# A change to a kernel

A Trainium2 kernel in Tile for eight cores. Each change is traced through the code before it is run; then its result is given, and at the end why.

## The inputs

From the reference program:

~~~python
kernel_name = 'mk_prb_d1_jaxref_r8_336b27'
_drawn_inputs = setup_float32
def setup_float32(seed: int=0):
    np.random.seed(seed)
    _w = jnp.asarray
    def _L0_attn_setup():
        import jax, jax.numpy as jnp
        import numpy as np
        EPS = 1e-06
        def _rmsnorm(x, scale):
            var = jnp.mean(jnp.square(x), axis=-1, keepdims=True)
            return x * jax.lax.rsqrt(var + EPS) * scale
        key = jax.random.key(0)
        ks = jax.random.split(key, 6)
        B, S, D, H, Dh = (2, 256, 128, 16, 64)
        x = jax.random.normal(ks[0], (B, S, D), dtype=jnp.float32)
        norm_scale = jnp.ones((D,), dtype=jnp.float32)
        wq = jax.random.normal(ks[1], (D, H, Dh), dtype=jnp.float32) / np.sqrt(D)
        wk = jax.random.normal(ks[2], (D, H, Dh), dtype=jnp.float32) / np.sqrt(D)
        wv = jax.random.normal(ks[3], (D, H, Dh), dtype=jnp.float32) / np.sqrt(D)
        w_out = jax.random.normal(ks[4], (H, Dh, D), dtype=jnp.float32) / np.sqrt(H * Dh)
        b_out = jnp.zeros((D,), dtype=jnp.float32)
        return {'x': x, 'norm_scale': norm_scale, 'wq': wq, 'wk': wk, 'wv': wv, 'w_out': w_out, 'b_out': b_out}
    _L0_attn_in = _L0_attn_setup()
    def _L0_ffn_setup():
        import jax, jax.numpy as jnp
        import numpy as np
        EMB, HID, E, TOPK = (128, 512, 8, 2)
        key = jax.random.key(0)
        ks = jax.random.split(key, 10)
        s = 0.02
        return {'x': jax.random.normal(ks[0], (4, 256, EMB), jnp.float32), 'rw1': s * jax.random.normal(ks[1], (EMB, HID), jnp.float32), 'rb1': jnp.zeros((HID,), jnp.float32), 'rw2': s * jax.random.normal(ks[2], (HID, E), jnp.float32), 'rb2': jnp.zeros((E,), jnp.float32), 'w1': s * jax.random.normal(ks[3], (E, EMB, HID), jnp.float32), 'b1': jnp.zeros((E, HID), jnp.float32), 'w2': s * jax.random.normal(ks[4], (E, HID, EMB), jnp.float32), 'b2': jnp.zeros((E, EMB), jnp.float32)}
    _L0_ffn_in = _L0_ffn_setup()
    _d = {'L0_attn_x': _L0_attn_in['x'], 'L0_attn_norm_scale': _L0_attn_in['norm_scale'], 'L0_attn_wq': _L0_attn_in['wq'], 'L0_attn_wk': _L0_attn_in['wk'], 'L0_attn_wv': _L0_attn_in['wv'], 'L0_attn_w_out': _L0_attn_in['w_out'], 'L0_attn_b_out': _L0_attn_in['b_out'], 'L0_ffn_rw1': _L0_ffn_in['rw1'], 'L0_ffn_rb1': _L0_ffn_in['rb1'], 'L0_ffn_rw2': _L0_ffn_in['rw2'], 'L0_ffn_rb2': _L0_ffn_in['rb2'], 'L0_ffn_w1': _L0_ffn_in['w1'], 'L0_ffn_b1': _L0_ffn_in['b1'], 'L0_ffn_w2': _L0_ffn_in['w2'], 'L0_ffn_b2': _L0_ffn_in['b2']}
    _x0 = _d['L0_attn_x']
    _d['L0_attn_x'] = jax.random.normal(jax.random.fold_in(jax.random.key(0), 1), (16, 512, 128), dtype=_x0.dtype)
    del _x0
    return _d
def setup_float32(seed=0):
    import zlib
    import numpy as np
    out = dict(_drawn_inputs(seed))
    spreads = {'L0_attn_norm_scale': (1.0, 0.2),
     'L0_attn_b_out': (0.0, 0.1),
     'L0_ffn_rb1': (0.0, 0.277),
     'L0_ffn_rb2': (0.0, 0.1),
     'L0_ffn_b1': (0.0, 0.46),
     'L0_ffn_b2': (0.0, 0.1)}
    factors = {}
    for name, (base, spread) in spreads.items():
        noise = np.random.default_rng([zlib.crc32(name.encode()), seed]).standard_normal(out[name].shape)
        drawn = base * np.exp(spread * noise) if base else spread * noise
        out[name] = jnp.asarray(drawn.astype(out[name].dtype))
    for name, factor in factors.items():
        out[name] = (out[name] * factor).astype(out[name].dtype)
    return out
def setup_inputs():
    return {k: jnp.asarray(v).astype(jnp.bfloat16) for k, v in setup_float32(0).items()}
~~~

## The kernel

This version passes the check below.

~~~python
import numpy as np
import ml_dtypes
import concourse.bass as bass
from concourse import mybir
from concourse.kernels.custom_comms.mesh import tile_mesh_allgather_device
F32 = mybir.dt.float32
BF = mybir.dt.bfloat16
ACT = mybir.ActivationFunctionType
ALU = mybir.AluOpType
AX = mybir.AxisListType
GROUP = [list(range(8))]
def input_shard_spec():
    return {"L0_attn_x": (("core_a", "core_b", "hbm"), None, None)}
def const_table():
    ident = np.eye(128, dtype=np.float32)
    e = np.zeros((128, 2, 32), np.float32)
    e[:, 0, 0] = 1
    e[:, 1, 1] = 1
    sel = np.zeros((128, 4, 128), np.float32)
    for u in range(4):
        for a in range(2):
            sel[(u // 2) * 4 + 2 * (u % 2) + a, u, 64 * a:64 * a + 64] = 1
    io = np.zeros((128, 8), np.float32)
    io[:] = np.arange(8)
    ones = np.ones((128, 128), np.float32)
    return np.concatenate([ident, e.reshape(128, -1), sel.reshape(128, -1), io, ones], 1).astype(ml_dtypes.bfloat16)
def kernel(tc, ins, outs):
    nc = tc.nc
    out = outs[0]
    x = ins["L0_attn_x"]
    ct = const_table()
    ctab = nc.inline_tensor(ct, name="ctab")
    from contextlib import ExitStack
    with ExitStack() as st:
        cp = st.enter_context(tc.sbuf_pool(name="consts", bufs=1))
        wk_ = st.enter_context(tc.sbuf_pool(name="work", bufs=2))
        pp = st.enter_context(tc.sbuf_pool(name="probs", bufs=4))
        ps = st.enter_context(tc.psum_pool(name="psS", bufs=2))
        pa = st.enter_context(tc.psum_pool(name="psA", bufs=4))
        def acc(shape=(128, 512), dt=F32):
            return pa.tile(list(shape), dt, tag="acc", name="acc")
        xs = cp.tile([128, 2, 4, 128], BF, name="xs")
        for b in range(2):
            nc.sync.dma_start(out=xs[:, b], in_=x[b].rearrange("(p j) d -> p j d", j=4))
        C = cp.tile([128, ct.shape[1]], BF, name="C")
        nc.scalar.dma_start(out=C[:], in_=ctab[:, :])
        ident = C[:, 0:128]
        E2 = C[:, 128:192].rearrange("p (i m) -> p i m", i=2)
        SEL = C[:, 192:704].rearrange("p (u m) -> p u m", u=4)
        IO8 = C[:, 704:712]
        ONES = C[:, 712:840]
        wq = cp.tile([128, 1024], BF, name="wq")
        wk = cp.tile([128, 1024], BF, name="wk")
        wv = cp.tile([128, 1024], BF, name="wv")
        nsc = cp.tile([128, 1], BF, name="nsc")
        nc.scalar.dma_start(out=nsc[:], in_=ins["L0_attn_norm_scale"].rearrange("(p o) -> p o", o=1))
        nc.sync.dma_start(out=wq[:], in_=ins["L0_attn_wq"].rearrange("d h e -> d (h e)"))
        nc.scalar.dma_start(out=wk[:], in_=ins["L0_attn_wk"].rearrange("d h e -> d (h e)"))
        nc.sync.dma_start(out=wv[:], in_=ins["L0_attn_wv"].rearrange("d h e -> d (h e)"))
        wo = cp.tile([128, 8, 128], BF, name="wo")
        nc.sync.dma_start(out=wo[:], in_=ins["L0_attn_w_out"].rearrange("(c h) e d -> (h e) c d", h=2))
        bo = cp.tile([1, 128], BF, name="bo")
        nc.sync.dma_start(out=bo[:], in_=ins["L0_attn_b_out"].rearrange("(o d) -> o d", o=1))
        rw1 = cp.tile([128, 512], BF, name="rw1")
        nc.sync.dma_start(out=rw1[:], in_=ins["L0_ffn_rw1"][:, :])
        rb1 = cp.tile([128, 4], BF, name="rb1")
        nc.sync.dma_start(out=rb1[:], in_=ins["L0_ffn_rb1"].rearrange("(c p) -> p c", p=128))
        rw2 = cp.tile([128, 4, 8], BF, name="rw2")
        nc.sync.dma_start(out=rw2[:], in_=ins["L0_ffn_rw2"].rearrange("(c p) e -> p c e", p=128))
        rb2 = cp.tile([1, 8], BF, name="rb2")
        nc.sync.dma_start(out=rb2[:], in_=ins["L0_ffn_rb2"].rearrange("(o d) -> o d", o=1))
        w1 = cp.tile([128, 8, 512], BF, name="w1")
        nc.gpsimd.dma_start(out=w1[:], in_=ins["L0_ffn_w1"].rearrange("e d h -> d e h"))
        w2 = cp.tile([128, 8, 4, 128], BF, name="w2")
        nc.gpsimd.dma_start(out=w2[:], in_=ins["L0_ffn_w2"].rearrange("e (c p) d -> p e c d", p=128))
        b1 = cp.tile([128, 8, 4], BF, name="b1")
        nc.gpsimd.dma_start(out=b1[:], in_=ins["L0_ffn_b1"].rearrange("e (c p) -> p e c", p=128))
        b2 = cp.tile([8, 128], BF, name="b2")
        nc.gpsimd.dma_start(out=b2[:], in_=ins["L0_ffn_b2"][:, :])
        neghalf = cp.tile([128, 8], F32, name="neghalf")
        nc.gpsimd.memset(neghalf[:], -0.5)
        Rrow = [cp.tile([128, 512], BF, name=f"Rrow{i}") for i in range(2)]
        for r in Rrow:
            nc.gpsimd.memset(r[:], 0.0)
        nsf = cp.tile([128, 1], F32, name="nsf")
        nc.vector.tensor_copy(nsf[:], nsc[:])
        for w in (wq, wk, wv):
            nc.vector.tensor_scalar(w[:], w[:], nsf[:, 0:1], None, ALU.mult)
        rb1f = cp.tile([128, 4], F32, name="rb1f")
        nc.vector.tensor_copy(rb1f[:], rb1[:])
        b1f = cp.tile([128, 8, 4], F32, name="b1f")
        nc.vector.tensor_copy(b1f[:], b1[:])
        xnT = cp.tile([128, 2, 512], BF, name="xnT")
        hT = cp.tile([128, 2, 512], BF, name="hT")
        for b in range(2):
            mv = wk_.tile([128, 4, 2], F32, name="mv")
            for j in range(4):
                bs = wk_.tile([128, 6], F32, name="bs")
                nc.vector.bn_stats(bs[:], xs[:, b, j])
                nc.vector.bn_aggr(mv[:, j], bs[:])
            ve = wk_.tile([128, 4], F32, name="ve")
            nc.vector.tensor_scalar(ve[:], mv[:, :, 1], 1e-5, None, ALU.add)
            rstd = wk_.tile([128, 4], F32, name="rstd")
            nc.gpsimd.tensor_tensor(rstd[:], ve[:], neghalf[:, 0:4], ALU.pow)
            ms = wk_.tile([128, 4], F32, name="ms")
            nc.vector.tensor_tensor(ms[:], mv[:, :, 1], rstd[:], ALU.mult)
            nc.vector.tensor_tensor(ms[:], ms[:], rstd[:], ALU.mult)
            nc.vector.tensor_scalar(ms[:], ms[:], 1e-6, None, ALU.add)
            r2 = wk_.tile([128, 4], F32, name="r2")
            nc.gpsimd.tensor_tensor(r2[:], ms[:], neghalf[:, 0:4], ALU.pow)
            nc.vector.tensor_tensor(r2[:], r2[:], rstd[:], ALU.mult)
            xn = wk_.tile([128, 4, 128], BF, name="xn")
            hh = wk_.tile([128, 4, 128], BF, name="hh")
            for j in range(4):
                nc.vector.tensor_scalar(hh[:, j], xs[:, b, j], mv[:, j, 0:1], r2[:, j:j + 1], ALU.subtract, ALU.mult)
                nc.vector.tensor_scalar(xn[:, j], xs[:, b, j], mv[:, j, 0:1], rstd[:, j:j + 1], ALU.subtract, ALU.mult)
            for src, dst in ((hh, hT), (xn, xnT)):
                t = acc((128, 512), BF)
                for j in range(4):
                    nc.tensor.transpose(t[:, j * 128:(j + 1) * 128], src[:, j], ident)
                nc.vector.tensor_copy(dst[:, b], t[:])
        V = cp.tile([128, 8, 1024], BF, name="V")
        qT = cp.tile([128, 8, 1024], BF, name="qT")
        kT = cp.tile([128, 8, 1024], BF, name="kT")
        def proj_qk(b, pr):
            for w, dst in ((wk, kT), (wq, qT)):
                t = acc()
                nc.tensor.matmul(t[:], w[:, pr * 128:(pr + 1) * 128], hT[:, b], start=True, stop=True)
                nc.vector.tensor_copy(dst[:, pr, b * 512:(b + 1) * 512], t[:])
        def proj_v(b, j):
            for half in range(2):
                t = acc()
                nc.tensor.matmul(t[:], hT[:, b, j * 128:(j + 1) * 128], wv[:, half * 512:(half + 1) * 512], start=True, stop=True)
                nc.vector.tensor_copy(V[:, b * 4 + j, half * 512:(half + 1) * 512], t[:])
        def scores(b, pr):
            P = pp.tile([128, 4, 2, 512], BF, name="P")
            for kc in range(4):
                S = ps.tile([128, 2, 512], F32, name="S")
                for a in range(2):
                    nc.tensor.matmul(S[:, a], kT[64 * a:64 * a + 64, pr, b * 512 + kc * 128:b * 512 + kc * 128 + 128],
                                     qT[64 * a:64 * a + 64, pr, b * 512:(b + 1) * 512], start=True, stop=True)
                nc.scalar.activation(P[:, kc], S[:], ACT.Exp, scale=0.125)
            return P
        Osb = cp.tile([128, 16, 512], BF, name="Osb")
        nv = cp.tile([128, 16, 512], BF, name="nv")
        def pv(b, pr, P):
            O = acc()
            for kc in range(4):
                for a in range(2):
                    h = 2 * pr + a
                    nc.tensor.matmul(O[64 * a:64 * a + 64], V[:, b * 4 + kc, h * 64:(h + 1) * 64], P[:, kc, a],
                                     start=(kc == 0), stop=(kc == 3))
            nc.vector.tensor_copy(Osb[:, b * 8 + pr], O[:])
        def zsum(Z, i, Ps):
            for kc in range(4):
                for q in range(4):
                    nc.tensor.matmul(Z[32 * q:32 * q + 32], E2[:, i], Ps[q // 2][:, kc, q % 2],
                                     start=(i == 0 and kc == 0), stop=(i == 1 and kc == 3), tile_position=(0, 32 * q))
        def normalize(b, g, Z):
            Zs = wk_.tile([128, 512], F32, name="Zs")
            nc.vector.tensor_copy(Zs[:], Z[:])
            zc = wk_.tile([128, 32], F32, name="zc")
            for i in range(2):
                for q in range(4):
                    r = i * 4 + q
                    nc.sync.dma_start(out=zc[r * 16:(r + 1) * 16, :], in_=Zs[32 * q + i:32 * q + i + 1, :])
            rc = wk_.tile([128, 32], F32, name="rc")
            nc.vector.reciprocal(rc[:], zc[:])
            rcb = wk_.tile([128, 32], BF, name="rcb")
            nc.vector.tensor_copy(rcb[:], rc[:])
            rr = Rrow[g % 2]
            nc.sync.dma_start(out=rr[0:8, :], in_=rcb[:])
            for u in range(4):
                RB = acc()
                nc.tensor.matmul(RB[:], SEL[:, u], rr[:], start=True, stop=True)
                k = b * 8 + g * 4 + u
                nc.vector.tensor_tensor(nv[:, k], Osb[:, k], RB[:], ALU.mult)
        units = [(b, pr) for b in range(2) for pr in range(8)]
        proj_qk(0, 0)
        for j in range(4):
            proj_v(0, j)
        Pq = {}
        Z = None
        for n, (b, pr) in enumerate(units):
            Pq[n] = scores(b, pr)
            if n + 1 < 16:
                proj_qk(*units[n + 1])
            if b == 0 and pr >= 4:
                proj_v(1, pr - 4)
            if n >= 1:
                m = n - 1
                pv(*units[m], Pq[m])
            if n % 2 == 0 and n >= 2:
                g2 = (n - 2) // 2
                if g2 % 2 == 0:
                    Z = acc()
                zsum(Z, g2 % 2, [Pq[n - 2], Pq[n - 1]])
                if g2 % 2 == 1:
                    normalize((n - 2) // 8, ((n - 2) % 8) // 4, Z)
        pv(*units[15], Pq[15])
        zsum(Z, 1, [Pq[14], Pq[15]])
        normalize(1, 1, Z)
        we = cp.tile([128, 8, 8], F32, name="we")
        weT = cp.tile([8, 8, 128], BF, name="weT")
        for b in range(2):
            rh = wk_.tile([128, 4, 512], BF, name="rh")
            for c in range(4):
                t = acc()
                nc.tensor.matmul(t[:], rw1[:, c * 128:(c + 1) * 128], xnT[:, b], start=True, stop=True)
                nc.scalar.activation(rh[:, c], t[:], ACT.Silu, bias=rb1f[:, c:c + 1])
            for j in range(4):
                t = acc((128, 8))
                for c in range(4):
                    nc.tensor.matmul(t[:], rh[:, c, j * 128:(j + 1) * 128], rw2[:, c], start=(c == 0), stop=False)
                nc.tensor.matmul(t[:], ONES[0:1, :], rb2[:], start=False, stop=True)
                lg = wk_.tile([128, 8], F32, name="lg")
                nc.vector.tensor_copy(lg[:], t[:])
                m8 = wk_.tile([128, 8], F32, name="m8")
                i8 = wk_.tile([128, 8], mybir.dt.uint32, name="i8")
                nc.vector.max(m8[:], lg[:])
                nc.vector.max_index(i8[:], m8[:], lg[:])
                i8f = wk_.tile([128, 8], F32, name="i8f")
                nc.vector.tensor_copy(i8f[:], i8[:])
                dl = wk_.tile([128, 1], F32, name="dl")
                nc.vector.tensor_tensor(dl[:], m8[:, 1:2], m8[:, 0:1], ALU.subtract)
                ex = wk_.tile([128, 2], F32, name="ex")
                nc.scalar.activation(ex[:, 1:2], dl[:], ACT.Exp)
                den = wk_.tile([128, 1], F32, name="den")
                nc.vector.tensor_scalar(den[:], ex[:, 1:2], 1.0, None, ALU.add)
                nc.vector.reciprocal(ex[:, 0:1], den[:])
                nc.vector.tensor_tensor(ex[:, 1:2], ex[:, 1:2], ex[:, 0:1], ALU.mult)
                t8 = b * 4 + j
                t1 = wk_.tile([128, 8], F32, name="t1")
                nc.vector.tensor_scalar(t1[:], IO8, i8f[:, 0:1], ex[:, 0:1], ALU.is_equal, ALU.mult)
                t2 = wk_.tile([128, 8], F32, name="t2")
                nc.vector.tensor_scalar(t2[:], IO8, i8f[:, 1:2], ex[:, 1:2], ALU.is_equal, ALU.mult)
                nc.vector.tensor_tensor(we[:, t8], t1[:], t2[:], ALU.add)
                web = wk_.tile([128, 8], BF, name="web")
                nc.vector.tensor_copy(web[:], we[:, t8])
                tt = acc((8, 128), BF)
                nc.tensor.transpose(tt[:], web[:], ident)
                nc.vector.tensor_copy(weT[:, t8], tt[:])
        res = cp.tile([128, 2, 4, 128], F32, name="res")
        for b in range(2):
            t = acc()
            for j in range(4):
                o = t[:, j * 128:(j + 1) * 128]
                for pr in range(8):
                    nc.tensor.matmul(o, nv[:, b * 8 + pr, j * 128:(j + 1) * 128], wo[:, pr], start=(pr == 0), stop=False)
                nc.tensor.matmul(o, ONES[0:1, :], bo[:], start=False, stop=False)
                nc.tensor.matmul(o, weT[:, b * 4 + j], b2[:], start=False, stop=True)
            nc.vector.tensor_tensor(res[:, b].rearrange("p j d -> p (j d)"), xs[:, b].rearrange("p j d -> p (j d)"), t[:], ALU.add)
        for e in range(8):
            for b in range(2):
                fh = wk_.tile([128, 4, 512], BF, name="fh")
                for c in range(4):
                    t = acc()
                    nc.tensor.matmul(t[:], w1[:, e, c * 128:(c + 1) * 128], xnT[:, b], start=True, stop=True)
                    nc.scalar.activation(fh[:, c], t[:], ACT.Silu, bias=b1f[:, e, c:c + 1])
                y = acc()
                for j in range(4):
                    for c in range(4):
                        nc.tensor.matmul(y[:, j * 128:(j + 1) * 128], fh[:, c, j * 128:(j + 1) * 128], w2[:, e, c], start=(c == 0), stop=(c == 3))
                for j in range(4):
                    nc.vector.scalar_tensor_tensor(res[:, b, j], y[:, j * 128:(j + 1) * 128], we[:, b * 4 + j, e:e + 1], res[:, b, j], ALU.mult, ALU.add)
        for b in range(2):
            mine = cp.tile([128, 512], BF, name=f"mine{b}")
            nc.vector.tensor_copy(mine[:], res[:, b].rearrange("p j d -> p (j d)"))
            every = cp.tile([128, 8, 512], BF, name=f"every{b}")
            tile_mesh_allgather_device(tc, every[:], mine[:], "R p f -> S p R f", replica_groups=GROUP)
            for R in range(8):
                nc.sync.dma_start(out=out[2 * R + b].rearrange("(p j) d -> p (j d)", j=4), in_=every[:, R])
~~~

## The check

Each version is built for the chip and then run in the instruction-level simulator with its race detector on. The run must end, and the outputs must be finite and agree with the reference within bounds. A version can fail by a data race, a semaphore race, a deadlock, NaN or inf, wrong values, a read of memory that it has not written, or a refusal by the build. The simulator fills memory that was never written with NaN and refuses most reads of bytes that still belong to an earlier tile. Tile gives a tile its slot at its first write; tiles of one tag take their slots in the order in which the code first writes them, while other ready work may be reordered; a deadlock over slots is found when the kernel is built.

## Change 1, to the kernel above

~~~diff
--- before.py
+++ after.py
@@ -1,5 +1,6 @@
 import numpy as np
 import ml_dtypes
+from contextlib import ExitStack
 import concourse.bass as bass
 from concourse import mybir
 from concourse.kernels.custom_comms.mesh import tile_mesh_allgather_device
@@ -7,266 +8,275 @@
 BF = mybir.dt.bfloat16
 ACT = mybir.ActivationFunctionType
 ALU = mybir.AluOpType
-AX = mybir.AxisListType
+ET = mybir.EngineType
 GROUP = [list(range(8))]
 def input_shard_spec():
     return {"L0_attn_x": (("core_a", "core_b", "hbm"), None, None)}
 def const_table():
     ident = np.eye(128, dtype=np.float32)
-    e = np.zeros((128, 2, 32), np.float32)
-    e[:, 0, 0] = 1
-    e[:, 1, 1] = 1
-    sel = np.zeros((128, 4, 128), np.float32)
-    for u in range(4):
-        for a in range(2):
-            sel[(u // 2) * 4 + 2 * (u % 2) + a, u, 64 * a:64 * a + 64] = 1
+    ones = np.ones((128, 32), np.float32)
     io = np.zeros((128, 8), np.float32)
     io[:] = np.arange(8)
-    ones = np.ones((128, 128), np.float32)
-    return np.concatenate([ident, e.reshape(128, -1), sel.reshape(128, -1), io, ones], 1).astype(ml_dtypes.bfloat16)
+    return np.concatenate([ident, ones, io], 1).astype(ml_dtypes.bfloat16)
 def kernel(tc, ins, outs):
     nc = tc.nc
     out = outs[0]
     x = ins["L0_attn_x"]
     ct = const_table()
     ctab = nc.inline_tensor(ct, name="ctab")
-    from contextlib import ExitStack
     with ExitStack() as st:
         cp = st.enter_context(tc.sbuf_pool(name="consts", bufs=1))
-        wk_ = st.enter_context(tc.sbuf_pool(name="work", bufs=2))
+        wp = st.enter_context(tc.sbuf_pool(name="work", bufs=2))
         pp = st.enter_context(tc.sbuf_pool(name="probs", bufs=4))
-        ps = st.enter_context(tc.psum_pool(name="psS", bufs=2))
-        pa = st.enter_context(tc.psum_pool(name="psA", bufs=4))
+        ps = st.enter_context(tc.psum_pool(name="psS", bufs=3))
+        pa = st.enter_context(tc.psum_pool(name="psA", bufs=2))
+        dp = st.enter_context(tc.tile_pool(name="dram", bufs=2, space=bass.MemoryType.DRAM))
         def acc(shape=(128, 512), dt=F32):
             return pa.tile(list(shape), dt, tag="acc", name="acc")
+        def stile(shape=(128, 2, 512), dt=F32):
+            return ps.tile(list(shape), dt, tag="S", name="S")
         xs = cp.tile([128, 2, 4, 128], BF, name="xs")
-        for b in range(2):
-            nc.sync.dma_start(out=xs[:, b], in_=x[b].rearrange("(p j) d -> p j d", j=4))
+        nc.sync.dma_start(out=xs[:, 0], in_=x[0].rearrange("(p j) d -> p j d", j=4))
         C = cp.tile([128, ct.shape[1]], BF, name="C")
         nc.scalar.dma_start(out=C[:], in_=ctab[:, :])
+        nc.sync.dma_start(out=xs[:, 1], in_=x[1].rearrange("(p j) d -> p j d", j=4))
         ident = C[:, 0:128]
-        E2 = C[:, 128:192].rearrange("p (i m) -> p i m", i=2)
-        SEL = C[:, 192:704].rearrange("p (u m) -> p u m", u=4)
-        IO8 = C[:, 704:712]
-        ONES = C[:, 712:840]
+        ONE = C[:, 128:129]
+        IO8 = C[:, 160:168]
+        rw1 = cp.tile([128, 512], BF, name="rw1")
+        nc.scalar.dma_start(out=rw1[:], in_=ins["L0_ffn_rw1"][:, :])
+        nsc = cp.tile([128, 1], BF, name="nsc")
+        nc.sync.dma_start(out=nsc[:], in_=ins["L0_attn_norm_scale"].rearrange("(p o) -> p o", o=1))
+        rb1 = cp.tile([128, 4], BF, name="rb1")
+        nc.scalar.dma_start(out=rb1[:], in_=ins["L0_ffn_rb1"].rearrange("(c p) -> p c", p=128))
         wq = cp.tile([128, 1024], BF, name="wq")
         wk = cp.tile([128, 1024], BF, name="wk")
         wv = cp.tile([128, 1024], BF, name="wv")
-        nsc = cp.tile([128, 1], BF, name="nsc")
-        nc.scalar.dma_start(out=nsc[:], in_=ins["L0_attn_norm_scale"].rearrange("(p o) -> p o", o=1))
+        nc.sync.dma_start(out=wk[:], in_=ins["L0_attn_wk"].rearrange("d h e -> d (h e)"))
         nc.sync.dma_start(out=wq[:], in_=ins["L0_attn_wq"].rearrange("d h e -> d (h e)"))
-        nc.scalar.dma_start(out=wk[:], in_=ins["L0_attn_wk"].rearrange("d h e -> d (h e)"))
         nc.sync.dma_start(out=wv[:], in_=ins["L0_attn_wv"].rearrange("d h e -> d (h e)"))
+        rw2 = cp.tile([128, 4, 8], BF, name="rw2")
+        nc.sync.dma_start(out=rw2[:], in_=ins["L0_ffn_rw2"].rearrange("(c p) e -> p c e", p=128))
+        rb2 = cp.tile([128, 8], BF, name="rb2")
+        nc.sync.dma_start(out=rb2[:], in_=bass.AP(ins["L0_ffn_rb2"].tensor if hasattr(ins["L0_ffn_rb2"], "tensor") else ins["L0_ffn_rb2"], 0, [[0, 128], [1, 8]]))
+        bo = cp.tile([128, 128], BF, name="bo")
+        nc.sync.dma_start(out=bo[:], in_=bass.AP(ins["L0_attn_b_out"].tensor if hasattr(ins["L0_attn_b_out"], "tensor") else ins["L0_attn_b_out"], 0, [[0, 128], [1, 128]]))
         wo = cp.tile([128, 8, 128], BF, name="wo")
         nc.sync.dma_start(out=wo[:], in_=ins["L0_attn_w_out"].rearrange("(c h) e d -> (h e) c d", h=2))
-        bo = cp.tile([1, 128], BF, name="bo")
-        nc.sync.dma_start(out=bo[:], in_=ins["L0_attn_b_out"].rearrange("(o d) -> o d", o=1))
-        rw1 = cp.tile([128, 512], BF, name="rw1")
-        nc.sync.dma_start(out=rw1[:], in_=ins["L0_ffn_rw1"][:, :])
-        rb1 = cp.tile([128, 4], BF, name="rb1")
-        nc.sync.dma_start(out=rb1[:], in_=ins["L0_ffn_rb1"].rearrange("(c p) -> p c", p=128))
-        rw2 = cp.tile([128, 4, 8], BF, name="rw2")
-        nc.sync.dma_start(out=rw2[:], in_=ins["L0_ffn_rw2"].rearrange("(c p) e -> p c e", p=128))
-        rb2 = cp.tile([1, 8], BF, name="rb2")
-        nc.sync.dma_start(out=rb2[:], in_=ins["L0_ffn_rb2"].rearrange("(o d) -> o d", o=1))
         w1 = cp.tile([128, 8, 512], BF, name="w1")
-        nc.gpsimd.dma_start(out=w1[:], in_=ins["L0_ffn_w1"].rearrange("e d h -> d e h"))
         w2 = cp.tile([128, 8, 4, 128], BF, name="w2")
-        nc.gpsimd.dma_start(out=w2[:], in_=ins["L0_ffn_w2"].rearrange("e (c p) d -> p e c d", p=128))
         b1 = cp.tile([128, 8, 4], BF, name="b1")
-        nc.gpsimd.dma_start(out=b1[:], in_=ins["L0_ffn_b1"].rearrange("e (c p) -> p e c", p=128))
-        b2 = cp.tile([8, 128], BF, name="b2")
-        nc.gpsimd.dma_start(out=b2[:], in_=ins["L0_ffn_b2"][:, :])
-        neghalf = cp.tile([128, 8], F32, name="neghalf")
+        B2X = cp.tile([128, 8, 128], BF, name="B2X")
+        nc.gpsimd.memset(B2X[:], 0.0)
+        neghalf = cp.tile([128, 16], F32, name="neghalf")
         nc.gpsimd.memset(neghalf[:], -0.5)
-        Rrow = [cp.tile([128, 512], BF, name=f"Rrow{i}") for i in range(2)]
-        for r in Rrow:
-            nc.gpsimd.memset(r[:], 0.0)
         nsf = cp.tile([128, 1], F32, name="nsf")
         nc.vector.tensor_copy(nsf[:], nsc[:])
-        for w in (wq, wk, wv):
-            nc.vector.tensor_scalar(w[:], w[:], nsf[:, 0:1], None, ALU.mult)
         rb1f = cp.tile([128, 4], F32, name="rb1f")
         nc.vector.tensor_copy(rb1f[:], rb1[:])
-        b1f = cp.tile([128, 8, 4], F32, name="b1f")
-        nc.vector.tensor_copy(b1f[:], b1[:])
         xnT = cp.tile([128, 2, 512], BF, name="xnT")
         hT = cp.tile([128, 2, 512], BF, name="hT")
-        for b in range(2):
-            mv = wk_.tile([128, 4, 2], F32, name="mv")
-            for j in range(4):
-                bs = wk_.tile([128, 6], F32, name="bs")
+        def layernorm(b):
+            mv = wp.tile([128, 4, 2], F32, name="mv")
+            for j in range(4):
+                bs = wp.tile([128, 6], F32, name="bs")
                 nc.vector.bn_stats(bs[:], xs[:, b, j])
                 nc.vector.bn_aggr(mv[:, j], bs[:])
-            ve = wk_.tile([128, 4], F32, name="ve")
-            nc.vector.tensor_scalar(ve[:], mv[:, :, 1], 1e-5, None, ALU.add)
-            rstd = wk_.tile([128, 4], F32, name="rstd")
-            nc.gpsimd.tensor_tensor(rstd[:], ve[:], neghalf[:, 0:4], ALU.pow)
-            ms = wk_.tile([128, 4], F32, name="ms")
-            nc.vector.tensor_tensor(ms[:], mv[:, :, 1], rstd[:], ALU.mult)
-            nc.vector.tensor_tensor(ms[:], ms[:], rstd[:], ALU.mult)
-            nc.vector.tensor_scalar(ms[:], ms[:], 1e-6, None, ALU.add)
-            r2 = wk_.tile([128, 4], F32, name="r2")
-            nc.gpsimd.tensor_tensor(r2[:], ms[:], neghalf[:, 0:4], ALU.pow)
-            nc.vector.tensor_tensor(r2[:], r2[:], rstd[:], ALU.mult)
-            xn = wk_.tile([128, 4, 128], BF, name="xn")
-            hh = wk_.tile([128, 4, 128], BF, name="hh")
-            for j in range(4):
-                nc.vector.tensor_scalar(hh[:, j], xs[:, b, j], mv[:, j, 0:1], r2[:, j:j + 1], ALU.subtract, ALU.mult)
-                nc.vector.tensor_scalar(xn[:, j], xs[:, b, j], mv[:, j, 0:1], rstd[:, j:j + 1], ALU.subtract, ALU.mult)
-            for src, dst in ((hh, hT), (xn, xnT)):
+            vv = wp.tile([128, 2, 4], F32, name="vv")
+            nc.vector.tensor_scalar(vv[:, 0], mv[:, :, 1], 1.0 + 1e-6, 1e-11, ALU.mult, ALU.add)
+            nc.vector.tensor_scalar(vv[:, 1], mv[:, :, 1], 1e-5, None, ALU.add)
+            rs = wp.tile([128, 2, 4], F32, name="rs")
+            nc.gpsimd.tensor_tensor(rs[:, 0], vv[:, 0], neghalf[:, 0:4], ALU.pow)
+            nc.gpsimd.tensor_tensor(rs[:, 1], vv[:, 1], neghalf[:, 0:4], ALU.pow)
+            nb = wp.tile([128, 4], F32, name="nb")
+            nc.vector.scalar_tensor_tensor(nb[:], mv[:, :, 0], -1.0, rs[:, 1], ALU.mult, ALU.mult)
+            xn = wp.tile([128, 4, 128], BF, name="xn")
+            hh = wp.tile([128, 4, 128], BF, name="hh")
+            for j in range(4):
+                nc.vector.tensor_scalar(hh[:, j], xs[:, b, j], mv[:, j, 0:1], rs[:, 0, j:j + 1], ALU.subtract, ALU.mult)
+                nc.scalar.activation(xn[:, j], xs[:, b, j], ACT.Identity, scale=rs[:, 1, j:j + 1], bias=nb[:, j:j + 1])
+            for which, (src, dst) in enumerate(((hh, hT), (xn, xnT))):
                 t = acc((128, 512), BF)
                 for j in range(4):
                     nc.tensor.transpose(t[:, j * 128:(j + 1) * 128], src[:, j], ident)
-                nc.vector.tensor_copy(dst[:, b], t[:])
+                if which == 0:
+                    nc.vector.tensor_scalar(dst[:, b], t[:], nsf[:, 0:1], None, ALU.mult)
+                else:
+                    nc.vector.tensor_copy(dst[:, b], t[:])
+        rh = cp.tile([128, 2, 4, 512], BF, name="rh")
+        def router_up(b):
+            for c2 in range(2):
+                t = stile()
+                for h in range(2):
+                    c = c2 * 2 + h
+                    nc.tensor.matmul(t[:, h], rw1[:, c * 128:(c + 1) * 128], xnT[:, b], start=True, stop=True)
+                for h in range(2):
+                    c = c2 * 2 + h
+                    nc.scalar.activation(rh[:, b, c], t[:, h], ACT.Silu, bias=rb1f[:, c:c + 1])
         V = cp.tile([128, 8, 1024], BF, name="V")
         qT = cp.tile([128, 8, 1024], BF, name="qT")
         kT = cp.tile([128, 8, 1024], BF, name="kT")
-        def proj_qk(b, pr):
+        def proj_qk(n):
+            b, pr = units[n]
             for w, dst in ((wk, kT), (wq, qT)):
                 t = acc()
                 nc.tensor.matmul(t[:], w[:, pr * 128:(pr + 1) * 128], hT[:, b], start=True, stop=True)
                 nc.vector.tensor_copy(dst[:, pr, b * 512:(b + 1) * 512], t[:])
-        def proj_v(b, j):
-            for half in range(2):
-                t = acc()
-                nc.tensor.matmul(t[:], hT[:, b, j * 128:(j + 1) * 128], wv[:, half * 512:(half + 1) * 512], start=True, stop=True)
-                nc.vector.tensor_copy(V[:, b * 4 + j, half * 512:(half + 1) * 512], t[:])
-        def scores(b, pr):
-            P = pp.tile([128, 4, 2, 512], BF, name="P")
-            for kc in range(4):
-                S = ps.tile([128, 2, 512], F32, name="S")
+        def proj_v(b, j, half):
+            t = acc()
+            nc.tensor.matmul(t[:], hT[:, b, j * 128:(j + 1) * 128], wv[:, half * 512:(half + 1) * 512], start=True, stop=True)
+            nc.vector.tensor_copy(V[:, b * 4 + j, half * 512:(half + 1) * 512], t[:])
+        def scores(n, P, k0):
+            b, pr = units[n]
+            for kc in (k0, k0 + 1):
+                S = stile()
                 for a in range(2):
                     nc.tensor.matmul(S[:, a], kT[64 * a:64 * a + 64, pr, b * 512 + kc * 128:b * 512 + kc * 128 + 128],
                                      qT[64 * a:64 * a + 64, pr, b * 512:(b + 1) * 512], start=True, stop=True)
                 nc.scalar.activation(P[:, kc], S[:], ACT.Exp, scale=0.125)
-            return P
         Osb = cp.tile([128, 16, 512], BF, name="Osb")
         nv = cp.tile([128, 16, 512], BF, name="nv")
-        def pv(b, pr, P):
+        def pv(n):
+            b, pr = units[n]
+            P = Pq[n]
             O = acc()
             for kc in range(4):
                 for a in range(2):
                     h = 2 * pr + a
                     nc.tensor.matmul(O[64 * a:64 * a + 64], V[:, b * 4 + kc, h * 64:(h + 1) * 64], P[:, kc, a],
                                      start=(kc == 0), stop=(kc == 3))
-            nc.vector.tensor_copy(Osb[:, b * 8 + pr], O[:])
-        def zsum(Z, i, Ps):
+            nc.vector.tensor_copy(Osb[:, n], O[:])
+        def zsum(n):
+            Z = acc()
             for kc in range(4):
                 for q in range(4):
-                    nc.tensor.matmul(Z[32 * q:32 * q + 32], E2[:, i], Ps[q // 2][:, kc, q % 2],
-                                     start=(i == 0 and kc == 0), stop=(i == 1 and kc == 3), tile_position=(0, 32 * q))
-        def normalize(b, g, Z):
-            Zs = wk_.tile([128, 512], F32, name="Zs")
-            nc.vector.tensor_copy(Zs[:], Z[:])
-            zc = wk_.tile([128, 32], F32, name="zc")
-            for i in range(2):
-                for q in range(4):
-                    r = i * 4 + q
-                    nc.sync.dma_start(out=zc[r * 16:(r + 1) * 16, :], in_=Zs[32 * q + i:32 * q + i + 1, :])
-            rc = wk_.tile([128, 32], F32, name="rc")
+                    nc.tensor.matmul(Z[32 * q:32 * q + 1], ONE, Pq[n + q // 2][:, kc, q % 2],
+                                     start=(kc == 0), stop=(kc == 3), tile_position=(0, 32 * q))
+            Zs = wp.tile([128, 512], F32, name="Zs")
+            for q in range(4):
+                pass
+            nc.vector.tensor_copy(Zs[0:97], Z[0:97])
+            zc = wp.tile([64, 32], F32, name="zc")
+            nc.sync.dma_start(out=zc[:], in_=Zs[0:97:32, :])
+            rc = wp.tile([64, 32], F32, name="rc")
             nc.vector.reciprocal(rc[:], zc[:])
-            rcb = wk_.tile([128, 32], BF, name="rcb")
+            rcb = wp.tile([64, 32], BF, name="rcb")
             nc.vector.tensor_copy(rcb[:], rc[:])
-            rr = Rrow[g % 2]
-            nc.sync.dma_start(out=rr[0:8, :], in_=rcb[:])
-            for u in range(4):
-                RB = acc()
-                nc.tensor.matmul(RB[:], SEL[:, u], rr[:], start=True, stop=True)
-                k = b * 8 + g * 4 + u
-                nc.vector.tensor_tensor(nv[:, k], Osb[:, k], RB[:], ALU.mult)
+            D = dp.tile([4, 512], BF, name="D")
+            nc.sync.dma_start(out=D[:, :].rearrange("r (p f) -> (r p) f", f=32), in_=rcb[:])
+            RB = wp.tile([128, 2, 512], BF, name="RB")
+            for a in range(2):
+                src = D[a:4:2, :].rearrange("u (o f) -> o u f", o=1).to_broadcast((64, 2, 512))
+                nc.sync.dma_start(out=RB[64 * a:64 * a + 64], in_=src)
+            nc.vector.tensor_tensor(nv[:, n:n + 2], Osb[:, n:n + 2], RB[:], ALU.mult)
         units = [(b, pr) for b in range(2) for pr in range(8)]
-        proj_qk(0, 0)
-        for j in range(4):
-            proj_v(0, j)
         Pq = {}
-        Z = None
-        for n, (b, pr) in enumerate(units):
-            Pq[n] = scores(b, pr)
-            if n + 1 < 16:
-                proj_qk(*units[n + 1])
-            if b == 0 and pr >= 4:
-                proj_v(1, pr - 4)
-            if n >= 1:
-                m = n - 1
-                pv(*units[m], Pq[m])
-            if n % 2 == 0 and n >= 2:
-                g2 = (n - 2) // 2
-                if g2 % 2 == 0:
-                    Z = acc()
-                zsum(Z, g2 % 2, [Pq[n - 2], Pq[n - 1]])
-                if g2 % 2 == 1:
-                    normalize((n - 2) // 8, ((n - 2) % 8) // 4, Z)
-        pv(*units[15], Pq[15])
-        zsum(Z, 1, [Pq[14], Pq[15]])
-        normalize(1, 1, Z)
+        res = cp.tile([128, 2, 4, 128], F32, name="res")
         we = cp.tile([128, 8, 8], F32, name="we")
-        weT = cp.tile([8, 8, 128], BF, name="weT")
+        weT = cp.tile([128, 128], BF, name="weT")
+        layernorm(0)
+        router_up(0)
+        proj_qk(0)
+        layernorm(1)
+        router_up(1)
+        proj_qk(1)
+        nc.scalar.dma_start(out=w1[:], in_=ins["L0_ffn_w1"].rearrange("e d h -> d e h"))
+        nc.scalar.dma_start(out=b1[:], in_=ins["L0_ffn_b1"].rearrange("e (c p) -> p e c", p=128))
+        nc.scalar.dma_start(out=w2[:], in_=ins["L0_ffn_w2"].rearrange("e (c p) d -> p e c d", p=128))
+        for t in range(8):
+            nc.gpsimd.dma_start(out=B2X[t * 8:(t + 1) * 8, t], in_=ins["L0_ffn_b2"][:, :])
+        b1f = cp.tile([128, 8, 4], F32, name="b1f")
+        nc.gpsimd.tensor_copy(b1f[:], b1[:])
         for b in range(2):
-            rh = wk_.tile([128, 4, 512], BF, name="rh")
-            for c in range(4):
-                t = acc()
-                nc.tensor.matmul(t[:], rw1[:, c * 128:(c + 1) * 128], xnT[:, b], start=True, stop=True)
-                nc.scalar.activation(rh[:, c], t[:], ACT.Silu, bias=rb1f[:, c:c + 1])
-            for j in range(4):
-                t = acc((128, 8))
-                for c in range(4):
-                    nc.tensor.matmul(t[:], rh[:, c, j * 128:(j + 1) * 128], rw2[:, c], start=(c == 0), stop=False)
-                nc.tensor.matmul(t[:], ONES[0:1, :], rb2[:], start=False, stop=True)
-                lg = wk_.tile([128, 8], F32, name="lg")
-                nc.vector.tensor_copy(lg[:], t[:])
-                m8 = wk_.tile([128, 8], F32, name="m8")
-                i8 = wk_.tile([128, 8], mybir.dt.uint32, name="i8")
-                nc.vector.max(m8[:], lg[:])
-                nc.vector.max_index(i8[:], m8[:], lg[:])
-                i8f = wk_.tile([128, 8], F32, name="i8f")
-                nc.vector.tensor_copy(i8f[:], i8[:])
-                dl = wk_.tile([128, 1], F32, name="dl")
-                nc.vector.tensor_tensor(dl[:], m8[:, 1:2], m8[:, 0:1], ALU.subtract)
-                ex = wk_.tile([128, 2], F32, name="ex")
-                nc.scalar.activation(ex[:, 1:2], dl[:], ACT.Exp)
-                den = wk_.tile([128, 1], F32, name="den")
-                nc.vector.tensor_scalar(den[:], ex[:, 1:2], 1.0, None, ALU.add)
-                nc.vector.reciprocal(ex[:, 0:1], den[:])
-                nc.vector.tensor_tensor(ex[:, 1:2], ex[:, 1:2], ex[:, 0:1], ALU.mult)
-                t8 = b * 4 + j
-                t1 = wk_.tile([128, 8], F32, name="t1")
-                nc.vector.tensor_scalar(t1[:], IO8, i8f[:, 0:1], ex[:, 0:1], ALU.is_equal, ALU.mult)
-                t2 = wk_.tile([128, 8], F32, name="t2")
-                nc.vector.tensor_scalar(t2[:], IO8, i8f[:, 1:2], ex[:, 1:2], ALU.is_equal, ALU.mult)
-                nc.vector.tensor_tensor(we[:, t8], t1[:], t2[:], ALU.add)
-                web = wk_.tile([128, 8], BF, name="web")
-                nc.vector.tensor_copy(web[:], we[:, t8])
-                tt = acc((8, 128), BF)
-                nc.tensor.transpose(tt[:], web[:], ident)
-                nc.vector.tensor_copy(weT[:, t8], tt[:])
-        res = cp.tile([128, 2, 4, 128], F32, name="res")
-        for b in range(2):
+            for j in range(4):
+                nc.gpsimd.tensor_tensor(res[:, b, j], xs[:, b, j], bo[:], ALU.add)
+        def router_down():
+            t = acc((128, 8, 8))
+            for b in range(2):
+                for j in range(4):
+                    for c in range(4):
+                        nc.tensor.matmul(t[:, b * 4 + j], rh[:, b, c, j * 128:(j + 1) * 128], rw2[:, c], start=(c == 0), stop=(c == 3))
+            lg = wp.tile([128, 8, 8], F32, name="lg")
+            nc.vector.tensor_tensor(lg[:], t[:], rb2[:, None, :].to_broadcast((128, 8, 8)), ALU.add)
+            m8 = wp.tile([128, 8, 8], F32, name="m8")
+            i8 = wp.tile([128, 8, 8], mybir.dt.uint32, name="i8")
+            for k in range(8):
+                nc.vector.max(m8[:, k], lg[:, k])
+                nc.vector.max_index(i8[:, k], m8[:, k], lg[:, k])
+            i8f = wp.tile([128, 8, 2], F32, name="i8f")
+            nc.vector.tensor_copy(i8f[:], i8[:, :, 0:2])
+            dl = wp.tile([128, 8], F32, name="dl")
+            nc.vector.tensor_tensor(dl[:], m8[:, :, 1], m8[:, :, 0], ALU.subtract)
+            ex = wp.tile([128, 2, 8], F32, name="ex")
+            nc.scalar.activation(ex[:, 1], dl[:], ACT.Exp)
+            den = wp.tile([128, 8], F32, name="den")
+            nc.vector.tensor_scalar(den[:], ex[:, 1], 1.0, None, ALU.add)
+            nc.vector.reciprocal(ex[:, 0], den[:])
+            nc.vector.tensor_tensor(ex[:, 1], ex[:, 1], ex[:, 0], ALU.mult)
+            oh = wp.tile([128, 2, 8, 8], F32, name="oh")
+            for k in range(2):
+                nc.vector.tensor_tensor(oh[:, k], IO8[:, None, :].to_broadcast((128, 8, 8)), i8f[:, :, k:k + 1].to_broadcast((128, 8, 8)), ALU.is_equal)
+                nc.vector.tensor_tensor(oh[:, k], oh[:, k], ex[:, k, :, None].to_broadcast((128, 8, 8)), ALU.mult)
+            nc.vector.tensor_tensor(we[:], oh[:, 0], oh[:, 1], ALU.add)
+            web = wp.tile([128, 128], BF, name="web")
+            nc.vector.memset(web[:], 0.0)
+            nc.vector.tensor_copy(web[:, 0:64], we[:].rearrange("p t e -> p (t e)"))
+            tt = acc((128, 128), BF)
+            nc.tensor.transpose(tt[:], web[:], ident)
+            nc.vector.tensor_copy(weT[:], tt[:])
+        def outproj(b):
             t = acc()
             for j in range(4):
                 o = t[:, j * 128:(j + 1) * 128]
                 for pr in range(8):
                     nc.tensor.matmul(o, nv[:, b * 8 + pr, j * 128:(j + 1) * 128], wo[:, pr], start=(pr == 0), stop=False)
-                nc.tensor.matmul(o, ONES[0:1, :], bo[:], start=False, stop=False)
-                nc.tensor.matmul(o, weT[:, b * 4 + j], b2[:], start=False, stop=True)
-            nc.vector.tensor_tensor(res[:, b].rearrange("p j d -> p (j d)"), xs[:, b].rearrange("p j d -> p (j d)"), t[:], ALU.add)
+                nc.tensor.matmul(o, weT[:], B2X[:, b * 4 + j], start=False, stop=True)
+            nc.vector.tensor_tensor(res[:, b].rearrange("p j d -> p (j d)"), res[:, b].rearrange("p j d -> p (j d)"), t[:], ALU.add)
+        vjobs = [(0, j, h) for h in range(2) for j in range(4)] + [(1, j, h) for h in range(2) for j in range(4)]
+        for n in range(17):
+            with tc.manual_schedule(engines={ET.PE, ET.Activation}):
+                if n < 16:
+                    Pq[n] = pp.tile([128, 4, 2, 512], BF, name="P")
+                    scores(n, Pq[n], 0)
+                if n == 0:
+                    for _ in range(4):
+                        proj_v(*vjobs.pop(0))
+                if n >= 1:
+                    pv(n - 1)
+                if n < 16:
+                    scores(n, Pq[n], 2)
+                if n == 0:
+                    router_down()
+                if n + 2 < 16:
+                    proj_qk(n + 2)
+                if vjobs and n >= 1:
+                    proj_v(*vjobs.pop(0))
+                if n % 2 == 0 and n >= 2:
+                    zsum(n - 2)
+                if n == 11:
+                    outproj(0)
         for e in range(8):
             for b in range(2):
-                fh = wk_.tile([128, 4, 512], BF, name="fh")
-                for c in range(4):
-                    t = acc()
-                    nc.tensor.matmul(t[:], w1[:, e, c * 128:(c + 1) * 128], xnT[:, b], start=True, stop=True)
-                    nc.scalar.activation(fh[:, c], t[:], ACT.Silu, bias=b1f[:, e, c:c + 1])
+                fh = wp.tile([128, 4, 512], BF, name="fh")
+                for c2 in range(2):
+                    t = stile()
+                    for h in range(2):
+                        c = c2 * 2 + h
+                        nc.tensor.matmul(t[:, h], w1[:, e, c * 128:(c + 1) * 128], xnT[:, b], start=True, stop=True)
+                    for h in range(2):
+                        c = c2 * 2 + h
+                        nc.scalar.activation(fh[:, c], t[:, h], ACT.Silu, bias=b1f[:, e, c:c + 1])
                 y = acc()
                 for j in range(4):
                     for c in range(4):
                         nc.tensor.matmul(y[:, j * 128:(j + 1) * 128], fh[:, c, j * 128:(j + 1) * 128], w2[:, e, c], start=(c == 0), stop=(c == 3))
                 for j in range(4):
                     nc.vector.scalar_tensor_tensor(res[:, b, j], y[:, j * 128:(j + 1) * 128], we[:, b * 4 + j, e:e + 1], res[:, b, j], ALU.mult, ALU.add)
+            if e == 0:
+                outproj(1)
         for b in range(2):
             mine = cp.tile([128, 512], BF, name=f"mine{b}")
             nc.vector.tensor_copy(mine[:], res[:, b].rearrange("p j d -> p (j d)"))
             every = cp.tile([128, 8, 512], BF, name=f"every{b}")
             tile_mesh_allgather_device(tc, every[:], mine[:], "R p f -> S p R f", replica_groups=GROUP)
-            for R in range(8):
-                nc.sync.dma_start(out=out[2 * R + b].rearrange("(p j) d -> p (j d)", j=4), in_=every[:, R])
+            nc.sync.dma_start(out=out[b:16:2].rearrange("R (p j) d -> p R (j d)", j=4), in_=every[:])
~~~

### Trace

**Step 1. The hunks.**
- Imports: `ET` replaces `AX`. The constant table becomes ident, 32 ones columns and iota, 168 columns in all. `E2`, `SEL` and the 128-wide `ONES` go.
- Pools: `psS` 3 slots, `psA` 2 slots, and a DRAM pool `dp`. `stile` uses tag S.
- Loads: reordered. `rb2` and `bo` are broadcast to 128 partitions through hand-built DRAM patterns. `B2X` replaces `b2`, `Rrow` is removed.
- `layernorm`: fused rms expression, xn on ScalarE, norm scale applied to hT instead of the weights.
- `router_up` and `router_down`: batched router. `weT` becomes [128,128].
- `zsum`: takes in normalize. One ones-column per matmul, Z copied as `Z[0:97]`, reciprocal in [64,32], bounce through DRAM tile `D`, broadcast into `RB`.
- Main loop: 17 trips under `tc.manual_schedule` for PE and Activation.
- Tail: `outproj(b)` inside the loops, FFN on S tiles, one output DMA per b.

**Step 2. Do the columns of the table match its readers?** `np.concatenate([ident, ones, io], 1)` puts ident at 0–127, ones at 128–159 and iota at 160–167. `ONE = C[:, 128:129]` and `IO8 = C[:, 160:168]` agree with that.

**Step 3. Space.** PSUM: S is [128,2,512] fp32, 4096 bytes or two banks, times 3 is six banks; acc is one bank times 2. The eight banks are filled exactly.
SBUF: consts come to about 148,032 bytes (V, qT, kT 49,152; Osb and nv 32,768; w1 and w2 16,384; every and mine 18,432; the rest small). Work is 12,448 × 2 = 24,896, probs 32,768. The sum is 205,696 against about 212,800 usable, so over 7,000 bytes remain.

**Step 4. Is the layernorm algebra the same?** The old factor was rstd·(v·rstd² + 1e-6)^-½, which equals (v + 1e-6(v + 1e-5))^-½. The new line has `1.0 + 1e-6` times v plus `1e-11`: the same value. `nb` = −mean·rstd, so Identity with scale and bias yields xn. The scale `nsf[:, 0:1]` indexes d, the partition of hT, and multiplying hT there equals scaling the rows of wq, wk and wv.

**Step 5. Router batch.** `t = acc((128, 8, 8))` is 256 bytes. Eight groups in one bank run one after another, each with `start=(c == 0)`. A later start clears bits, not data, as the Trainium skill's PSUM page says, and the earlier groups are already complete. All 128 partitions are written, so `lg` reads good data. `i8f` takes the first two indices. `weT` row t·8+e meets `B2X[t * 8:(t + 1) * 8, t]`, which holds b2. Rows 64–127 are zero on both sides by `memset(web)` and `memset(B2X)`. Values stand.

**Step 6. Can the slots deadlock under fixed PE and ACT order?** n=0: scores 0 and 1, four `proj_v` through two acc slots freed by VectorE copies, scores 2 and 3, then `router_down`, whose transpose waits on VectorE and one ScalarE Exp that sits after the four score Exps. `proj_qk(2)` follows. n=4 needs P slot 0: its readers are `pv(0)` at n=1 and `zsum(0)` at n=2, both earlier. n=11: `outproj(0)` needs nv 0–7, finished by `zsum(6)` at n=8. n=16: `pv(15)` then `zsum(14)`. Each wait points back to earlier work. No cycle is found. The body of `manual_schedule` is not printed.

**Step 7. What does the new Z tile hold before it is read?** The old matmul wrote `Z[32 * q:32 * q + 32]` from the 32-column `E2[:, i]`, so four q covered all 128 partitions. The new one has

`nc.tensor.matmul(Z[32 * q:32 * q + 1], ONE, Pq[n + q // 2][:, kc, q % 2], ...)`

with one stationary column. q=0,1,2,3 write partitions 0, 32, 64 and 96 only. No memset or other write to Z exists. The loop `for q in range(4): pass` does nothing. Then

`nc.vector.tensor_copy(Zs[0:97], Z[0:97])`

reads 97 partitions × 512 columns. Partitions 1–31, 33–63 and 65–95, 93 of them, are read without a write by this tile.

**Step 8. Might those bytes count as written after all?** At n=2 the acc tag has already rotated through transposes, `proj_v`, `proj_qk`, `pv(0)` and `pv(1)` tiles, each 128 partitions high. Z takes one of two slots at its first matmul. Its 93 other rows still hold an earlier tile's bytes. The Trainium skill's PSUM page says a matmul sets the written bit for the whole quadrant's columns while leaving the data of inactive partitions untouched; this affects accumulation, and puts no data from Z there. The check refuses most reads of bytes that still belong to an earlier tile. The rows of no interest in `Zs` are never used, since `Zs[0:97:32, :]` picks rows 0, 32, 64 and 96, so the values would come out right if the read were tolerated. The read itself happens on every schedule, in every `zsum`, first at n=2.

**Step 9. The rest of the normalisation.** Four rows of 512 fill zc's 64 × 32 in order, row q at partitions 16q onward. `D` is [4,512], whose `(r p) f` view matches. `D[a:4:2]` gives rows a and a+2, i.e. units 0 and 1 for head a, into `RB[64a:64a+64, u]`. That agrees with P's `Pq[n + q // 2]` and `q % 2`. The stepped partition access is dim 0 of a DMA source. `D` and `RB` are tiles, so their order is tracked.

**Step 10. The remaining places.** `res` is seeded by gpsimd as xs + bo, all SBUF. `outproj(1)` after e=0 adds to it, and the accumulation commutes. FFN S tiles are filled per bank by complete matmuls before Silu. `out[b:16:2]` with `R (p j)` gives the rows 2R+b. `vjobs` supplies four at n=0 and one per trip until 12; `pv(8)` at n=9 needs V for b=1, heads 0 and 1 in half 0, whose jobs 8–11 run at n=5–8. Half 1 is jobs 12–15, n=9–12, before `pv(12)` at n=13. For b=0, half 1 is jobs 4–7 at n=1–4, before `pv(4)` at n=5. All writers precede their readers.

**Step 11. Weighing.** One fault stands: the copy of `Z[0:97]` over 93 partitions that Z never wrote. It is certain on every schedule and is met in the first `zsum`. The arithmetic elsewhere agrees, and no cycle or overflow appeared. The forecast is a refusal for reading bytes of an earlier tile; the doubt is whether the check's tracking goes partition by partition.

Verdict before the run: it reads memory that it has not written, or goes out of bounds (chance of passing: 24 in 100).

### Result

The version read memory that it had not written, or went out of bounds.

~~~text
concourse.bass_interp.WorkerFailure: Worker process crashed during simulation: 1 (exit code 1), 2 (exit code 1), 3 (exit code 1), 4 (exit code 1), 5 (exit code 1), 6 (exit code 1), 7 (exit code 1), 8 (exit code 1)
Worker 1 raised RuntimeError: Attempt to read data for psum tensor acc_487 (id: 41) accessed memory that's potentially conflicting with
- acc_481 (line 35, id: 39)
(The other workers' errors are in this exception's `raised`, and on stderr.)
~~~

## Trying a fix

Steps 7 and 8 found this. acc_487 is, by the code, a Z tile of `zsum`, and acc_481 likely the earlier acc tile whose bytes remain in 93 of the 97 rows copied. A repair can write those rows; the table already holds 32 ones columns for it.

~~~diff
--- before.py
+++ after.py
@@ -42,5 +42,5 @@
         nc.sync.dma_start(out=xs[:, 1], in_=x[1].rearrange("(p j) d -> p j d", j=4))
         ident = C[:, 0:128]
-        ONE = C[:, 128:129]
+        ONE = C[:, 128:160]
         IO8 = C[:, 160:168]
         rw1 = cp.tile([128, 512], BF, name="rw1")
@@ -151,5 +151,5 @@
             for kc in range(4):
                 for q in range(4):
-                    nc.tensor.matmul(Z[32 * q:32 * q + 1], ONE, Pq[n + q // 2][:, kc, q % 2],
+                    nc.tensor.matmul(Z[32 * q:32 * q + 32], ONE, Pq[n + q // 2][:, kc, q % 2],
                                      start=(kc == 0), stop=(kc == 3), tile_position=(0, 32 * q))
             Zs = wp.tile([128, 512], F32, name="Zs")
~~~

Four matmul groups of 32 ones columns now write all 128 partitions of Z, each group in its own quadrant, so `Z[0:97]` is covered and every row of a quadrant holds the same sum. Rows 0, 32, 64 and 96 keep their values, and no space or matmul count changes. The risk left is a fault past the first `zsum` that this stop hid: the DRAM bounce, the fixed order or the stepped output DMA. Chance of passing: 84 in 100.

The patched version passed the check.

The run confirms that Z's unwritten rows were the fault, and that nothing behind the first `zsum` fails the check; the patched version was not run on a chip. The patch cures the read by writing all 128 partitions of Z. It gives up only the one-column stationary operand. Copying rows 0, 32, 64 and 96 one by one would be another place to mend; it was not run. Neither hunk was tested alone.

## Why change 1 failed

The rule is the checker's, stated in the check and seen in the message: a PSUM tile may not be read where its bytes still belong to an earlier tile. Before the change the 32-column `E2[:, i]` protected these lines, since the four q together wrote all of Z.

A chip would likely not be harmed (not run): the code uses only four rows of Zs, so the stale rows are copied and dropped. Only the checker was seen to object.

The trace in hindsight. Step 7 decided it with its count of written against read partitions. Step 8 named an earlier acc tile as owner of the bytes, as the message does, and gave the reason why the values would have come out right. Step 6 rested on the unprinted body of `manual_schedule`. The doubt in step 11 is settled: writing one partition in each quadrant did not make the other rows count as Z's. The trace named no second fault, and the patched version supports its steps on space, slots and values in the simulator.

To carry over. When a matmul's stationary operand is narrowed to fewer columns, recount the PSUM partitions it still writes against the partition range of the copy that evacuates the tile, even if the extra rows are later discarded.
